# A change to a kernel

A Trainium2 kernel in Tile for eight cores. Each change is traced through the code before it is run; then its result is given, and at the end why.

## The inputs

From the reference program:

~~~python
kernel_name = 'mk_macaron_d1_jaxref_r8_542a7a'
_drawn_inputs = setup_float32
def setup_float32(seed: int=0):
    np.random.seed(seed)
    _w = jnp.asarray
    def _L0_attn_setup():
        import jax, jax.numpy as jnp
        import numpy as np
        B, L, D, H = (4, 128, 128, 16)
        HD = D // H
        MAX_LEN = 128
        SCALE = HD ** 0.5
        def _rel_idx(seq_len):
            r = jnp.arange(seq_len)
            dist = r[None, :] - r[:, None]
            return jnp.clip(dist, -MAX_LEN, MAX_LEN) + MAX_LEN
        key = jax.random.key(0)
        ks = jax.random.split(key, 7)
        sd = 1.0 / np.sqrt(D)
        x = jax.random.normal(ks[0], (B, L, D), dtype=jnp.float32)
        Wq = jax.random.normal(ks[1], (D, D), dtype=jnp.float32) * sd
        Wk = jax.random.normal(ks[2], (D, D), dtype=jnp.float32) * sd
        Wv = jax.random.normal(ks[3], (D, D), dtype=jnp.float32) * sd
        Wo = jax.random.normal(ks[4], (D, D), dtype=jnp.float32) * sd
        pek = jax.random.normal(ks[5], (2 * MAX_LEN + 1, HD), dtype=jnp.float32) / np.sqrt(HD)
        pev = jax.random.normal(ks[6], (2 * MAX_LEN + 1, HD), dtype=jnp.float32) / np.sqrt(HD)
        return {'x': x, 'Wq': Wq, 'Wk': Wk, 'Wv': Wv, 'Wo': Wo, 'pek': pek, 'pev': pev}
    _L0_attn_in = _L0_attn_setup()
    def _L0_ffn_setup():
        import jax, jax.numpy as jnp
        import numpy as np
        B, S, D = (4, 512, 128)
        DD = 4 * D
        N_EXPERTS = 8
        CAPACITY = 1.0
        LN_EPS = 1e-05
        key = jax.random.key(0)
        ks = jax.random.split(key, 8)
        s1 = 1.0 / np.sqrt(D)
        s2 = 1.0 / np.sqrt(DD)
        return {'x': jax.random.normal(ks[0], (B, S, D), jnp.float32), 'gate_w': jax.random.normal(ks[1], (N_EXPERTS, D), jnp.float32) * 0.02, 'ln_w': jnp.ones((D,), jnp.float32), 'ln_b': jnp.zeros((D,), jnp.float32), 'fc1s': jax.random.normal(ks[2], (N_EXPERTS, DD, D), jnp.float32) * s1, 'b1s': jax.random.normal(ks[3], (N_EXPERTS, DD), jnp.float32) * s1, 'fc2s': jax.random.normal(ks[4], (N_EXPERTS, D, DD), jnp.float32) * s2, 'b2s': jax.random.normal(ks[5], (N_EXPERTS, D), jnp.float32) * s2}
    _L0_ffn_in = _L0_ffn_setup()
    _d = {'L0_attn_x': _L0_attn_in['x'], 'L0_attn_Wq': _L0_attn_in['Wq'], 'L0_attn_Wk': _L0_attn_in['Wk'], 'L0_attn_Wv': _L0_attn_in['Wv'], 'L0_attn_Wo': _L0_attn_in['Wo'], 'L0_attn_pek': _L0_attn_in['pek'], 'L0_attn_pev': _L0_attn_in['pev'], 'L0_ffn_gate_w': _L0_ffn_in['gate_w'], 'L0_ffn_ln_w': _L0_ffn_in['ln_w'], 'L0_ffn_ln_b': _L0_ffn_in['ln_b'], 'L0_ffn_fc1s': _L0_ffn_in['fc1s'], 'L0_ffn_b1s': _L0_ffn_in['b1s'], 'L0_ffn_fc2s': _L0_ffn_in['fc2s'], 'L0_ffn_b2s': _L0_ffn_in['b2s']}
    _x0 = _d['L0_attn_x']
    _d['L0_attn_x'] = jax.random.normal(jax.random.fold_in(jax.random.key(0), 1), (16, 256, 128), dtype=_x0.dtype)
    del _x0
    return _d
def setup_float32(seed=0):
    import zlib
    import numpy as np
    out = dict(_drawn_inputs(seed))
    spreads = {'L0_ffn_ln_w': (1.0, 0.6), 'L0_ffn_ln_b': (0.0, 0.8)}
    factors = {'L0_ffn_b1s': 8.0, 'L0_ffn_b2s': 8.0}
    for name, (base, spread) in spreads.items():
        noise = np.random.default_rng([zlib.crc32(name.encode()), seed]).standard_normal(out[name].shape)
        drawn = base * np.exp(spread * noise) if base else spread * noise
        out[name] = jnp.asarray(drawn.astype(out[name].dtype))
    for name, factor in factors.items():
        out[name] = (out[name] * factor).astype(out[name].dtype)
    return out
def setup_inputs():
    return {k: jnp.asarray(v).astype(jnp.bfloat16) for k, v in setup_float32(0).items()}
~~~

## The kernel

This version passes the check below. Parts that the changes do not touch are left out, as marked.

~~~python
import numpy as np
import concourse.bass as bass
from concourse import mybir
F32 = mybir.dt.float32
F16 = mybir.dt.float16
BF = mybir.dt.bfloat16
ACT = mybir.ActivationFunctionType
ALU = mybir.AluOpType
AX = mybir.AxisListType
GROUPS = [list(range(8))]
EPS = 1e-5
ROUNDS = 6
WAYS = 17
STAGE = 3
CORES = ("core_a", "core_b", "hbm")
def input_shard_spec():
    return {
        "L0_attn_x": (CORES, None, None),
        "L0_ffn_fc1s": (CORES, None, None),
        "L0_ffn_fc2s": (CORES, None, None),
    }
class Ctx:
    pass
def bcast(ap, dim, n):
    return ap.unsqueeze(dim).broadcast_to(list(ap.shape[:dim]) + [n] + list(ap.shape[dim:]))
def setup(k):
    nc, tc, cst, stg, ps, ins = k.nc, k.tc, k.cst, k.stg, k.ps, k.ins
    k.x_sb = cst.tile([128, 4, 128], BF, name="x_sb")
    fc1n = stg.tile([128, 4, 128], BF, name="fc1n")
    fc2n = stg.tile([128, 512], BF, name="fc2n")
    gln = stg.tile([10, 128], BF, name="gln")
    b1n = stg.tile([8, 512], BF, name="b1n")
    b2n = stg.tile([8, 128], BF, name="b2n")
    wn = {n: stg.tile([128, 128], BF, name="n" + n) for n in ("Wq", "Wk", "Wv", "Wo")}
    ekn = stg.tile([128, 3, 2, 64], BF, name="ekn")
    k.pvn = pvn = stg.tile([128, 2048], BF, name="pvn")
# ... lines 37 to 46 left out
    tab = nc.dram_tensor("pe_tab", [2, 391, 8], BF)
# ... lines 48 to 51 left out
    k.idb = cst.tile([128, 128], BF, name="idb")
    nc.gpsimd.memset(k.idb[:], 0.0)
    nc.gpsimd.affine_select(k.idb[:], k.idb[:], pattern=[[-1, 128]], compare_op=ALU.not_equal, fill=1.0, base=0, channel_multiplier=1)
    k.idf = cst.tile([128, 128], F32, name="idf")
    nc.gpsimd.memset(k.idf[:], 0.0)
    nc.gpsimd.affine_select(k.idf[:], k.idf[:], pattern=[[-1, 128]], compare_op=ALU.not_equal, fill=1.0, base=0, channel_multiplier=1)
    k.blk = cst.tile([128, 128], F32, name="blk")
    nc.gpsimd.memset(k.blk[:], 1.0)
    bv = k.blk[:].rearrange("p (j s) -> p j s", s=8)
    nc.gpsimd.affine_select(bv, bv, pattern=[[-8, 16], [0, 8]], compare_op=ALU.is_ge, fill=0.0, base=0, channel_multiplier=1)
    nc.gpsimd.affine_select(bv, bv, pattern=[[8, 16], [0, 8]], compare_op=ALU.is_ge, fill=0.0, base=7, channel_multiplier=-1)
    hm = k.blk[:].rearrange("p (h s) -> p h s", s=8)[:, :, 0]
    k.hmr = stg.tile([128, 16], F32, name="hmr")
    nc.gpsimd.memset(k.hmr[:], 1.0)
    nc.gpsimd.affine_select(k.hmr[:], k.hmr[:], pattern=[[8, 16]], compare_op=ALU.is_ge, fill=0.0, base=-120, channel_multiplier=1)
    nc.gpsimd.affine_select(k.hmr[:], k.hmr[:], pattern=[[-8, 16]], compare_op=ALU.is_ge, fill=0.0, base=127, channel_multiplier=-1)
    jint = stg.tile([128, 1], mybir.dt.int32, name="jint")
    nc.gpsimd.iota(jint[:], pattern=[[0, 1]], base=8, channel_multiplier=1)
    k.onesf = cst.tile([128, 1], F32, name="onesf")
    nc.vector.memset(k.onesf[:], 1.0)
    k.mhalf = cst.tile([128, 8], F32, name="mhalf")
    nc.vector.memset(k.mhalf[:], -0.5)
    ones = stg.tile([128, 128], BF, name="ones")
    nc.vector.memset(ones[:], 1.0)
    k.ones1 = cst.tile([1, 128], F32, name="ones1")
    nc.vector.memset(k.ones1[:], 1.0)
    warm = stg.tile([1, 1], F32, name="warm")
    k.warm = warm
    nc.scalar.activation(warm[:], k.ones1[0:1, 0:1], ACT.Exp)
    xTp = ps.tile([128, 4, 128], BF, name="xTp", tag="mid")
    for i in range(4):
        nc.tensor.transpose(xTp[:, i, :], k.x_sb[:, i, :], k.idb[:])
    k.xT0 = cst.tile([128, 4, 128], BF, name="xT0")
    nc.scalar.copy(k.xT0[:], xTp[:])
    w1 = stg.tile([128, 512], BF, name="w1")
    w2 = stg.tile([128, 512], BF, name="w2")
    t1 = ps.tile([128, 4, 128], BF, name="t1", tag="mid")
# ... lines 89 to 91 left out
    gl = cst.tile([128, 10], F32, name="gl")
    k.gwB = cst.tile([128, 8], BF, name="gwB")
    k.gsum = cst.tile([128, 8], F32, name="gsum")
    k.gwT, k.lnT = gl[:, 0:8], gl[:, 8:10]
    def gate_consts():
        tg = ps.tile([128, 10], BF, name="tg", tag="sm")
        nc.tensor.transpose(tg[:], gln[:], k.idb[0:10, 0:10])
        nc.vector.tensor_copy(k.gwB[:], tg[:, 0:8])
        nc.vector.tensor_copy(gl[:], tg[:])
        gs = ps.tile([128, 8], F32, name="gs", tag="sm")
        nc.tensor.matmul(gs[:], lhsT=ones[:], rhs=k.gwB[:], start=True, stop=True)
        nc.vector.tensor_copy(k.gsum[:], gs[:])
    k.gate_consts = gate_consts
    def send1():
        cc, s1 = k.cc, k.sems.pop(0)
        i1 = cc.remote_dma_broadcast_einops(k.W1[:], w1[:], remote_sem=s1, repeat="R p f -> S p R f")
        cc.wait_inc(s1, i1, acquire=[k.W1[:]])
    k.send1 = send1
    def send2():
        t2 = ps.tile([128, 4, 128], BF, name="t2", tag="mid")
        f2 = fc2n[:].rearrange("d (p a) -> d a p", a=4)
        for a in range(4):
            nc.tensor.transpose(t2[:, a, :], f2[:, a, :], k.idb[:])
        nc.scalar.copy(w2[:], t2[:].rearrange("p a f -> p (a f)"))
        cc, s2 = k.cc, k.sems.pop(0)
        i2 = cc.remote_dma_broadcast_einops(k.W2[:], w2[:], remote_sem=s2, repeat="R p f -> S p R f")
        cc.wait_inc(s2, i2, acquire=[k.W2[:]])
    k.send2 = send2
    def tables():
        k.b16 = cst.tile([128, 16], F16, name="b16")
        nc.vector.tensor_copy(k.b16[:], hm)
        nc.vector.tensor_scalar(jint[:], jint[:], 3, None, op0=ALU.logical_shift_right)
        jf = stg.tile([128, 1], F32, name="jf")
        nc.vector.tensor_copy(jf[:], jint[:])
        k.jst = cst.tile([128, ROUNDS], F32, name="jst")
        for r in range(ROUNDS):
            nc.vector.tensor_scalar(k.jst[:, r:r + 1], jf[:], float(WAYS) ** -(r + 1), None, op0=ALU.mult)
    k.tables = tables
    def biases():
        k.b1T = cst.tile([128, 4, 8], F32, name="b1T")
        tb1 = ps.tile([128, 4, 8], BF, name="tb1", tag="mid")
        b1v = b1n[:].rearrange("e (p a) -> e a p", a=4)
        for a in range(4):
            nc.tensor.transpose(tb1[:, a, :], b1v[:, a, :], k.idb[0:8, 0:8])
        nc.vector.tensor_copy(k.b1T[:], tb1[:])
    k.biases = biases
    def tps(dst, src, rows, cols, tag="sm"):
        t = ps.tile([cols, rows], BF, name="tp", tag=tag)
        nc.tensor.transpose(t[:], src, k.idb[0:rows, 0:rows])
        nc.vector.tensor_copy(dst, t[:])
    k.im = stg.tile([32, 4], F32, name="im")
    k.rep = stg.tile([8, 32], BF, name="rep")
    def consts_x():
        nc.vector.tensor_reduce(k.im[:], k.idf[0:32, 0:32].rearrange("p (e i) -> p i e", i=4), axis=AX.X, op=ALU.max)
        nc.vector.tensor_copy(k.rep[:].rearrange("p (e i) -> p e i", i=4), bcast(k.idf[0:8, 0:8], 2, 4))
    k.consts_x = consts_x
    def consts_a():
        b2p = ps.tile([32, 128], F32, name="b2p", tag="sm")
        nc.tensor.matmul(b2p[:], lhsT=k.rep[:], rhs=b2n[:], start=True, stop=True)
        k.b2x = cst.tile([32, 4, 128], BF, name="b2x")
        nc.vector.tensor_tensor(k.b2x[:], bcast(b2p[:], 1, 4), bcast(k.im[:], 2, 128), op=ALU.mult)
    k.consts_a = consts_a
    def qkvo():
        k.WT = cst.tile([128, 4, 128], BF, name="WT")
        t = ps.tile([128, 4, 128], BF, name="tw", tag="sm")
        for j, n in enumerate(("Wq", "Wk", "Wv", "Wo")):
            nc.tensor.transpose(t[:, j, :], wn[n][:], k.idb[:])
        nc.vector.tensor_copy(k.WT[:], t[:])
        k.WqT, k.WkT, k.WvT, k.WoT = [k.WT[:, j, :] for j in range(4)]
    k.consts_q = qkvo
    def consts_m():
        k.mcol = cst.tile([128, 8], F32, name="mcol")
        nc.vector.tensor_reduce(k.mcol[:], hm.rearrange("p (c m) -> p m c", m=8), axis=AX.X, op=ALU.max)
        mr = stg.tile([128, 8], F32, name="mr")
        nc.vector.tensor_reduce(mr[:], k.hmr[:].rearrange("p (c m) -> p m c", m=8), axis=AX.X, op=ALU.max)
        k.mrev = cst.tile([128, 64], F32, name="mrev")
        nc.vector.tensor_copy(k.mrev[:].rearrange("p (q r) -> p q r", r=8), bcast(mr[:], 1, 8))
        k.bm = cst.tile([128, 2], F32, name="bm")
        nc.vector.tensor_reduce(k.bm[:], hm.rearrange("p (r b s) -> p b r s", b=2, s=2), axis=AX.XY, op=ALU.max)
        rbm = stg.tile([128, 8], F32, name="rbm")
        nc.vector.tensor_reduce(rbm[:], hm.rearrange("p (c s) -> p c s", s=2), axis=AX.X, op=ALU.max)
        hs = stg.tile([128, 16], F32, name="hs")
        nc.vector.tensor_reduce(hs[:], k.idf[:].rearrange("p (c h) -> p h c", h=16), axis=AX.X, op=ALU.max)
        k.SelZ = cst.tile([128, 8, 16, 8], BF, name="SelZ")
        k.WqR = cst.tile([128, 16, 8, 8], BF, name="WqR")
        nc.gpsimd.tensor_copy(k.WqR[:], bcast(k.WqT.rearrange("p (h d) -> p h d", d=8), 2, 8))
        hsb = stg.tile([128, 16, 8], BF, name="hsb")
        nc.gpsimd.tensor_copy(hsb[:], bcast(hs[:], 2, 8))
        k.hsb, k.rbm = hsb, rbm
    k.consts_m = consts_m
    def consts_z():
        nc.gpsimd.tensor_tensor(k.SelZ[:].rearrange("p c h d -> p c (h d)"), bcast(k.hsb[:].rearrange("p h d -> p (h d)"), 1, 8), bcast(k.rbm[:], 2, 128), op=ALU.mult)
    k.consts_z = consts_z
    def consts_b(after):
        nc.vector.tensor_copy(pvn[0:1, 0:1], after)
        for c in range(2):
            nc.sync.dma_start(out=ekn[:, :, c, :], in_=bass.AP(tensor=ta.tensor, offset=ta.offset, ap=[[8, 128], [1024, 3], [1, 64]]))
        nc.sync.dma_start(out=pvn[:], in_=bass.AP(tensor=ta.tensor, offset=ta.offset + 391 * 8 + 56, ap=[[8, 128], [1, 2048]]))
        k.wor = stg.tile([128, 8, 8, 16], BF, name="wor")
        nc.gpsimd.tensor_copy(k.wor[:], bcast(wn["Wo"][:].rearrange("o (h d) -> o d h", d=8), 2, 8))
        k.PVS = cst.tile([128, 64, 33], BF, name="PVS")
        nc.gpsimd.memset(k.PVS[:, :, 32:33], 1.0)
        k.V1 = cst.tile([128, 4, 16, 32], BF, name="V1")
        nc.gpsimd.memset(k.V1[:], 0.0)
    k.consts_b = consts_b
    def consts_p():
        nc.gpsimd.tensor_copy(k.PVS[:, :, 0:32], pvn[:].rearrange("p (c m) -> p c m", m=32))
    k.consts_p = consts_p
    def consts_c():
        k.EK = cst.tile([128, 384], BF, name="EK")
        t = ps.tile([128, 3, 128], BF, name="tek", tag="sm")
        for t_ in range(3):
            nc.tensor.transpose(t[:, t_, :], ekn[:, t_].rearrange("p c d -> p (c d)"), k.idb[:])
        nc.vector.tensor_copy(k.EK[:], t[:].rearrange("p t c -> p (t c)"))
    k.consts_c = consts_c
    k.WoZ = cst.tile([128, 8, 128], BF, name="WoZ")
    def consts_d(dq=0):
        t = ps.tile([128, 4, 128], BF, name="tz", tag="sm")
        for j in range(4):
            nc.tensor.transpose(t[:, j, :], k.wor[:, 4 * dq + j].rearrange("o c h -> o (c h)"), k.idb[:])
        nc.vector.tensor_copy(k.WoZ[:, 4 * dq:4 * dq + 4, :], t[:])
    k.consts_d = consts_d
    k.consts_e = lambda: consts_d(1)
def warm(k, n, tag="big"):
    t = k.ps.tile([128, 512], F32, name="warm", tag=tag)
    for _ in range(n):
        k.nc.tensor.matmul(t[:], lhsT=k.idb[:], rhs=k.xT0[:].rearrange("p i t -> p (i t)"), start=True, stop=True, skip_group_check=True)
def stats(k, x, two):
    nc, wk = k.nc, k.wk
    st = wk.tile([128, 4, 6], F32, name="bst", tag="bst")
    mv = wk.tile([128, 4, 2], F32, name="bmv", tag="bmv")
# ... lines 223 to 226 left out
    ve = wk.tile([128, 2, 4], F32, name="ve", tag="ve")
    nc.vector.tensor_scalar(ve[:, 0], mv[:, :, 1], EPS, None, op0=ALU.add)
    n = 1
    if two:
        nc.vector.scalar_tensor_tensor(ve[:, 1], ve[:, 0], EPS, mv[:, :, 1], op0=ALU.mult, op1=ALU.add)
        n = 2
    rs = wk.tile([128, 2, 4], F32, name="rs", tag="rs")
    for a in reversed(range(n)):
        nc.gpsimd.tensor_tensor(rs[:, a], ve[:, a], k.mhalf[:, 0:4], op=ALU.pow)
    return mv, rs
def ffn(k, x, xs, xT, xout, first):
    nc, tc, wk, ps = k.nc, k.tc, k.wk, k.ps
    mv, rs = stats(k, xs, True)
    if not first:
        k.nc.scalar.copy(x[:], xs[:])
    if first:
        k.send1()
        k.gate_consts()
    lg = ps.tile([128, 4, 8], F32, name="lg", tag="sm")
    for i in range(4):
        nc.tensor.matmul(lg[:, i, :], lhsT=xT[:, i, :], rhs=k.gwB[:] if first else k.gwT, start=True, stop=True)
    mg = wk.tile([128, 4, 8], F32, name="mg", tag="mg")
    warm(k, 3 if first else 4)
    nc.vector.tensor_tensor(mg[:], bcast(mv[:, :, 0], 2, 8), bcast(k.gsum[:], 1, 4), op=ALU.mult)
    nc.vector.tensor_tensor(mg[:], lg[:], mg[:], op=ALU.subtract)
    mx = wk.tile([128, 4], F32, name="mx", tag="mx")
    nc.vector.tensor_reduce(mx[:], mg[:], axis=AX.X, op=ALU.max)
    ex = wk.tile([128, 4, 8], F32, name="ex", tag="ex")
    nc.vector.tensor_tensor(ex[:], mg[:], bcast(mx[:], 2, 8), op=ALU.subtract)
    if first:
        k.biases()
        k.send2()
        warm(k, 3)
        k.tables()
    ab = wk.tile([128, 3, 4], F32, name="ab", tag="ab")
    nc.vector.scalar_tensor_tensor(ab[:, 2], mv[:, :, 0], -1.0, rs[:, 1], op0=ALU.mult, op1=ALU.mult)
    yn = wk.tile([128, 4, 128], BF, name="yn", tag="yn")
    tpy = ps.tile([128, 512], BF, name="tpy", tag="mid")
    for i in range(4):
        if i % 2 == 0:
            nc.vector.tensor_scalar(yn[:, i, :], x[:, i, :], mv[:, i, 0:1], rs[:, 1, i:i + 1], op0=ALU.subtract, op1=ALU.mult)
        else:
            nc.scalar.activation(yn[:, i, :], x[:, i, :], ACT.Identity, scale=rs[:, 1, i:i + 1], bias=ab[:, 2, i:i + 1])
    for i in (0, 2, 1, 3):
        nc.tensor.transpose(tpy[:, i * 128:(i + 1) * 128], yn[:, i, :], k.idb[:])
    nc.vector.tensor_tensor(ex[:], ex[:], bcast(rs[:, 0], 2, 8), op=ALU.mult)
    nc.scalar.activation(ex[:], ex[:], ACT.Exp)
    nc.scalar.activation(k.warm[:], k.ones1[0:1, 0:1], ACT.Gelu_apprx_tanh)
    yT = wk.tile([128, 512], BF, name="yT", tag="yT")
    nc.vector.tensor_scalar(yT[:], tpy[:], k.lnT[:, 0:1], k.lnT[:, 1:2], op0=ALU.mult, op1=ALU.add)
    sm = wk.tile([128, 4], F32, name="sm_", tag="sm_")
    nc.vector.tensor_reduce(sm[:], ex[:], axis=AX.X, op=ALU.add)
    nc.vector.reciprocal(sm[:], sm[:])
    p = wk.tile([128, 8, 4], F32, name="p", tag="p")
    nc.vector.tensor_tensor(p[:], ex[:].rearrange("p i e -> p e i"), bcast(sm[:], 1, 8), op=ALU.mult)
    sr = wk.tile([128, 512], F32, name="sr", tag="sr")
    cn = wk.tile([128, ROUNDS], F16, name="cn", tag="cn")
    n = wk.tile([128, ROUNDS], F32, name="n", tag="n")
    ljs = wk.tile([128, ROUNDS], F32, name="ljs", tag="ljs")
    w = wk.tile([128, 8, 4], F32, name="w", tag="w")
    wT = wk.tile([32, 128], BF, name="wT", tag="wT")
    def compare(r):
        jk = wk.tile([128, 512], BF, name="jk", tag="jk")
        nc.vector.tensor_scalar(jk[:], sr[:], th[:, r:r + 1], None, op0=ALU.is_ge, op1=ALU.add, accum_out=cn[:, r:r + 1])
        if r + 1 < ROUNDS:
            nc.vector.tensor_tensor(ljs[:, r:r + 1], lo[:, r:r + 1], k.jst[:, r + 1:r + 2], op=ALU.add)
    def spread():
        nc.sync.dma_start(out=sr[:], in_=bass.AP(tensor=rcv[:, :].tensor, offset=rcv[:, :].offset, ap=[[0, 16], [512, 8], [1, 512]]))
    def count(r):
        step = float(WAYS) ** -(r + 1)
        c = ps.tile([128, 16], F32, name="c", tag="sm")
        nc.tensor.matmul(c[:], lhsT=cn[:, r:r + 1].broadcast_to([128, 128]), rhs=k.b16[:], start=True, stop=True)
        ge = wk.tile([128, 16], F32, name="ge", tag="ge")
        nc.vector.tensor_scalar(ge[:], c[:], 511.5, None, op0=ALU.is_ge, op1=ALU.add, accum_out=n[:, r:r + 1])
        if r + 1 < ROUNDS:
            nc.vector.tensor_scalar(th[:, r + 1:r + 2], n[:, r:r + 1], step, ljs[:, r:r + 1], op0=ALU.mult, op1=ALU.add)
        nc.vector.tensor_scalar(lo[:, r + 1:r + 2], n[:, r:r + 1], step, lo[:, r:r + 1], op0=ALU.mult, op1=ALU.add)
        if r + 1 < ROUNDS:
            compare(r + 1)
        else:
            inc = cc.remote_dma_broadcast_einops(tr[:], lo[0:1, ROUNDS:ROUNDS + 1], remote_sem=st, repeat="R p c -> S p (R c)")
            cc.wait_inc(st, inc, acquire=[tr[:]])
    def weigh():
        tb = ps.tile([128, 8], F32, name="tb", tag="sm")
        nc.tensor.matmul(tb[:], lhsT=k.ones1[:], rhs=tr[:], start=True, stop=True)
        nc.vector.tensor_tensor(w[:], p[:], bcast(tb[:], 2, 4), op=ALU.is_ge)
        nc.vector.tensor_tensor(w[:], w[:], p[:], op=ALU.mult)
    def weigh_t():
        wTp = ps.tile([32, 128], F32, name="wTp", tag="sm")
        nc.tensor.transpose(wTp[:], w[:].rearrange("p e i -> p (e i)"), k.idf[:])
        nc.vector.tensor_copy(wT[:], wTp[:])
    oe = wk.tile([128, 8, 4, 128], BF, name="oe", tag="oe")
    os = wk.tile([128, 8, 4, 128], BF, name="os", tag="os")
    wb = [bcast(w[:, e, :], 2, 128) for e in range(8)]
    hs, hT, o = {}, {}, {}
    def up(u):
        e, f = u // 2, u % 2
        if u:
            h = ps.tile([128, 2, 512], F32, name="h", tag="big")
            hs[u] = [h[:, j, :] for j in range(2)]
        else:
            hs[u] = [ps.tile([128, 512], F32, name="h", tag="mid")[:] for _ in range(2)]
        for j in range(2):
            a = 2 * f + j
            nc.tensor.matmul(hs[u][j], lhsT=k.W1[:, e, 128 * a:128 * a + 128], rhs=yT[:], start=True, stop=True)
    def gelu(u):
        e, f = u // 2, u % 2
        if f == 0:
            hT[e] = wk.tile([128, 4, 512], BF, name="hT", tag="hT", bufs=3)
        for j in range(2):
            a = 2 * f + j
            nc.scalar.activation(hT[e][:, a, :], hs[u][j], ACT.Gelu_apprx_tanh, bias=k.b1T[:, a, e:e + 1])
    def down(u):
        e, f = u // 2, u % 2
        if f == 0:
            o[e] = ps.tile([128, 4, 128], F32, name="o", tag="mid")[:]
        for j in range(2):
            a = 2 * f + j
            for i in range(4):
                nc.tensor.matmul(o[e][:, i, :], lhsT=hT[e][:, a, i * 128:(i + 1) * 128], rhs=k.W2[:, e, 128 * a:128 * a + 128],
                                 start=(a == 0 and i == 0), stop=(a == 3), skip_group_check=True)
    def gather(e):
        nc.tensor.matmul(acc[:], lhsT=k.idb[:], rhs=os[:, e].rearrange("p i d -> p (i d)"), start=False, stop=False, skip_group_check=True)
    at = k.slots[0 if first else 1]
    up(0)
    pTp = ps.tile([32, 128], F32, name="pTp", tag="sm")
    nc.tensor.transpose(pTp[:], p[:].rearrange("p e i -> p (e i)"), k.idf[:])
    pT = wk.tile([32, 128], F32, name="pT", tag="pT")
# ... lines 355 to 358 left out
    cc.wait_inc(sa, inc, acquire=[rcv[:, :]])
    nc.vector.tensor_scalar(ab[:, 0], rs[:, 0], 0.5, 1.0, op0=ALU.mult, op1=ALU.add)
    nc.vector.scalar_tensor_tensor(ab[:, 1], mv[:, :, 0], -0.5, rs[:, 0], op0=ALU.mult, op1=ALU.mult)
    lo = wk.tile([128, ROUNDS + 1], F32, name="lo", tag="lo")
    th = wk.tile([128, ROUNDS + 1], F32, name="th", tag="th")
    nc.vector.memset(lo[:, 0:1], 0.0)
    nc.vector.tensor_copy(th[:, 0:1], k.jst[:, 0:1])
    base = wk.tile([128, 4, 128], F32, name="base", tag="base")
    for i in range(4):
        nc.gpsimd.tensor_scalar(base[:, i, :], x[:, i, :], ab[:, 0, i:i + 1], ab[:, 1, i:i + 1], op0=ALU.mult, op1=ALU.add)
    if first:
        k.consts_b(pT[0:1, 0:1])
    up(1)
    warm(k, 4, "sm")
    for u in range(16):
        gelu(u)
        if u + 2 < 16:
            up(u + 2)
        for ev in at.get(u, ()):
            if ev == "s":
                spread()
            elif ev == "k":
                compare(0)
            elif ev == "w":
                weigh()
                for e in range(5):
                    (nc.gpsimd if e < 2 else nc.vector).tensor_tensor(os[:, e], oe[:, e], wb[e], op=ALU.mult)
            elif ev == "t":
                weigh_t()
            elif isinstance(ev, str):
                getattr(k, "consts_" + ev)()
            else:
                count(ev)
        if u == 15:
            acc = ps.tile([128, 512], F32, name="acc", tag="sm")
            nc.tensor.matmul(acc[:], lhsT=wT[:], rhs=k.b2x[:].rearrange("p i d -> p (i d)"), start=True, stop=False, skip_group_check=True)
            gather(2)
            gather(3)
            gather(0)
        down(u)
        e = u // 2
        if u % 2 and e < 6:
            nc.vector.tensor_copy(oe[:, e], o[e])
        if u == (14 if first else 13):
            nc.vector.tensor_tensor(os[:, 6], o[6], wb[6], op=ALU.mult)
    for e in (5,):
        for i in range(4):
            nc.scalar.activation(os[:, e, i], oe[:, e, i], ACT.Copy, scale=w[:, e, i:i + 1])
    if first:
        nc.scalar.activation(k.warm[:], hT[7][0:1, 3, 0:1], ACT.Exp)
    for e in (4, 6, 1, 5):
        gather(e)
    for t in range(2):
        nc.vector.tensor_tensor(os[:, 7, 2 * t:2 * t + 2], o[7][:, 2 * t:2 * t + 2], wb[7][:, 2 * t:2 * t + 2], op=ALU.mult)
        nc.tensor.matmul(acc[:, 256 * t:256 * t + 256], lhsT=k.idb[:], rhs=os[:, 7, 2 * t:2 * t + 2].rearrange("p i d -> p (i d)"), start=False, stop=True, skip_group_check=True)
    av = acc[:].rearrange("p (i d) -> p i d", i=4)
    for t in range(2):
        nc.vector.scalar_tensor_tensor(xout[:, 2 * t:2 * t + 2], av[:, 2 * t:2 * t + 2], 0.5, base[:, 2 * t:2 * t + 2], op0=ALU.mult, op1=ALU.add)
def attention(k, x, x2T):
    nc, wk, ps = k.nc, k.wk, k.ps
    mv, rs = stats(k, x, False)
    x1p = ps.tile([128, 4, 128], F32, name="x1p", tag="sm")
    for i in range(4):
        nc.tensor.transpose(x1p[:, i, :], x[:, i, :], k.idf[:])
    x1T = wk.tile([128, 4, 128], F32, name="x1T", tag="x1T")
    nc.scalar.copy(x1T[:], x1p[:])
    warm(k, 6)
    nb = wk.tile([128, 4], F32, name="nb", tag="nb")
    nc.vector.scalar_tensor_tensor(nb[:], mv[:, :, 0], -1.0, rs[:, 0], op0=ALU.mult, op1=ALU.mult)
    xb = wk.tile([128, 4, 128], BF, name="xb", tag="yn")
    for i in range(4):
        if i % 2 == 0:
            nc.vector.tensor_scalar(xb[:, i, :], x[:, i, :], mv[:, i, 0:1], rs[:, 0, i:i + 1], op0=ALU.subtract, op1=ALU.mult)
        else:
            nc.scalar.activation(xb[:, i, :], x[:, i, :], ACT.Identity, scale=rs[:, 0, i:i + 1], bias=nb[:, i:i + 1])
    tpx = ps.tile([128, 4, 128], BF, name="tpa", tag="sm")
    for i in (0, 2, 1, 3):
        nc.tensor.transpose(tpx[:, i, :], xb[:, i, :], k.idb[:])
    xT = wk.tile([128, 512], BF, name="xT", tag="yT")
# ... lines 438 to 442 left out
    qp = ps.tile([128, 2, 256], F32, name="qp", tag="sm")
    QT = wk.tile([128, 2, 256], BF, name="QT", tag="QT")
    KT = wk.tile([128, 2, 256], BF, name="KT", tag="KT")
# ... lines 446 to 448 left out
    QX = wk.tile([128, 256, 2, 8], BF, name="QX", tag="QX")
    xu = xT[:].rearrange("d (b u q) -> d u q b", b=2, u=4)
    gq = {}
    def qx_mm(u):
        if u == 0:
            t = ps.tile([128, 8, 64, 2], F32, name="gq", tag="big")
            gq[u] = [t[:, 0:4], t[:, 4:8]]
        else:
            gq[u] = [ps.tile([128, 4, 64, 2], F32, name="gq", tag="mid")[:] for _ in range(2)]
        for h in range(8):
            for c in range(2):
                nc.tensor.matmul(gq[u][h // 4][64 * c:64 * c + 64, h % 4], lhsT=k.WqR[:, 8 * c + h].rearrange("p r d -> p (r d)"), rhs=xu[:, u],
                                 start=True, stop=True, skip_group_check=True, tile_position=(0, 64 * c))
    def qx(u, hh):
        dst = QX[:, 64 * u:64 * u + 64, :, 4 * hh:4 * hh + 4].rearrange("p q b h -> p h q b")
        nc.vector.tensor_tensor(dst, gq[u][hh], bcast(bcast(k.mrev[:], 1, 4), 3, 2), op=ALU.mult)
    QH = k.QH[:].rearrange("p (f h b q) -> p f h b q", f=2, h=8, b=2)
    def head(f, h, eng):
        src = QT[:, f].rearrange("p (b q) -> p b q", b=2)
        if eng == "v":
            nc.vector.tensor_scalar(QH[:, f, h], src, k.mcol[:, h:h + 1], None, op0=ALU.mult)
        elif eng == "p":
            nc.gpsimd.tensor_tensor(QH[:, f, h], src, bcast(bcast(k.mcol[:, h:h + 1], 1, 2)[:, :, 0], 2, 128), op=ALU.mult)
        else:
            nc.scalar.activation(QH[:, f, h], src, ACT.Copy, scale=k.mcol[:, h:h + 1])
    qx_mm(0)
    kp = ps.tile([128, 2, 256], F32, name="kp", tag="sm")
# ... lines 476 to 490 left out
    P = {}
    for half in range(2):
        for kt in range(half + 1):
            P[half, kt] = wk.tile([128, 128, 32], BF, name="P%d%d" % (half, kt), tag="P", bufs=3)
    units = [(u, kt, t) for u in range(4) for kt in reversed(range(u // 2 + 1)) for t in range(2)]
    Ss = {}
    def scores(n):
        u, kt, t = units[n]
        q0 = 64 * u + 32 * t
        Ss[n] = S = ps.tile([128, 2, 512], F32, name="S", tag="big")
        Sc = S[:].rearrange("p c (q b h) -> p c b q h", b=2, h=8)
        for b in range(2):
            for c in range(2):
                nc.tensor.matmul(Sc[:, c, b], lhsT=KTv[64 * c:64 * c + 64, kt, b],
                                 rhs=QH[64 * c:64 * c + 64, u // 2, :, b, q0 % 128:q0 % 128 + 32].rearrange("p h q -> p q h"),
                                 start=(b == 0), stop=False, skip_group_check=True, tile_position=(64 * c, 0))
        for j in range(4):
            q = q0 + 8 * j
            w0 = 128 * kt - q + 255
            for c in range(2):
                nc.tensor.matmul(S[:, c, 128 * j:128 * j + 128], lhsT=k.EK[64 * c:64 * c + 64, w0:w0 + 128],
                                 rhs=QX[64 * c:64 * c + 64, q:q + 8].rearrange("p q b h -> p (q b h)"), start=False, stop=True,
                                 skip_group_check=True, tile_position=(64 * c, 0))
    def exps(n):
        u, kt, t = units[n]
        half = u // 2
        qh = 64 * (u % 2) + 32 * t
        Pt = P[half, kt][:, qh:qh + 32, :]
        nc.scalar.activation(Pt.rearrange("p q (b c h) -> p c (q b) h", b=2, c=2), Ss[n][:].rearrange("p c (x h) -> p c x h", h=8), ACT.Exp, scale=float(8.0 ** -0.5))
        if kt == half:
            nc.gpsimd.affine_select(Pt, Pt, pattern=[[1, 32], [0, 32]], compare_op=ALU.is_ge, fill=0.0, base=qh, channel_multiplier=-1)
    OT = wk.tile([128, 2, 256], BF, name="OT", tag="OT")
    Rl = wk.tile([128, 8, 8, 2, 8], BF, name="Rl", tag="Rl")
    rrm = wk.tile([128, 8, 2, 8], F32, name="rrm", tag="rrm")
    rr = wk.tile([128, 64], F32, name="rr", tag="rr")
    rh = wk.tile([128, 2, 64], BF, name="rh", tag="rh")
    R, Rs, O, rc, rcs = {}, {}, {}, {}, {}
    def relv(u, a, kts=None):
        half = u // 2
        kts = range(half, -1, -1) if kts is None else kts
        if (u, a) not in R:
            R[u, a] = ps.tile([128, 8, 33], F32, name="R", tag="mid")
        for j in range(8):
            q4 = 16 * u + 8 * a + j
            q1 = q4 % 32
            for kt in kts:
                nc.tensor.matmul(R[u, a][:, j, :], lhsT=P[half, kt][:, 4 * q1:4 * q1 + 4, :].rearrange("p r c -> p (r c)"),
                                 rhs=k.PVS[:, 63 - q4 + 32 * kt, :], start=(j == 0 and kt == half), stop=(kt == 0), skip_group_check=True)
    def relv_rec(u, check=None):
        sl = slice(16 * u, 16 * u + 16)
        for a in range(2):
            nc.vector.reciprocal(rr[:, 16 * u + 8 * a:16 * u + 8 * a + 8], R[u, a][:, :, 32])
        c = check() if check else None
        nc.vector.tensor_copy(rh[:, 0, sl], rr[:, sl])
        nc.vector.tensor_tensor(rh[:, 1, sl], rr[:, sl], rh[:, 0, sl], op=ALU.subtract)
        return c
    def relv_mul(u, a):
        s8 = slice(16 * u + 8 * a, 16 * u + 8 * a + 8)
        src, eng = R[u, a], nc.vector
        if (u, a) in Rs:
            src, eng = Rs[u, a], nc.gpsimd
        eng.tensor_tensor(rrm[:, 2 * u + a], bcast(rr[:, s8], 1, 2), bcast(k.bm[:], 2, 8), op=ALU.mult)
        for r in range(4):
            pr = slice(32 * r, 32 * r + 32)
            v = src[pr, :, 8 * (3 - r):8 * (3 - r) + 8].rearrange("p q m -> p m q")
            eng.tensor_tensor(Rl[pr, 2 * u + a], bcast(v, 2, 2), bcast(rrm[pr, 2 * u + a], 1, 8), op=ALU.mult)
    def relv_copy(u, a):
        Rs[u, a] = wk.tile([128, 8, 33], F32, name="Rs", tag="Rs", bufs=2)
        nc.scalar.copy(Rs[u, a][:], R[u, a][:])
    def relv_out(u):
        relv_rec(u)
        relv_mul(u, 0)
        relv_mul(u, 1)
    def content(half, kts=None, bs=range(2)):
        if half not in O:
            O[half] = ps.tile([128, 2, 128], F32, name="O", tag="sm")
        for kt in (range(half, -1, -1) if kts is None else kts):
            for b in bs:
                for h in range(4):
                    for g in range(4):
                        nc.tensor.matmul(O[half][32 * g:32 * g + 32, b, :], lhsT=k.V1[:, 2 * b + kt, 4 * g + h, :], rhs=P[half, kt][:, :, 16 * b + 4 * g + h],
                                         start=(b == 0 and h == 0 and kt == half), stop=(h == 3 and kt == 0), skip_group_check=True, tile_position=(0, 32 * g))
    def content_rec(half, b):
        if half not in rc:
            rc[half] = ps.tile([128, 2, 32, 4], F32, name="rc", tag="sm")
        for r in range(4):
            for t in range(2):
                nc.tensor.matmul(rc[half][:, b, :, r], lhsT=k.SelZ[:, 2 * r + b].rearrange("p h d -> p (h d)"), rhs=rh[:, t, 32 * half:32 * half + 32],
                                 start=(t == 0), stop=(t == 1), skip_group_check=True)
    def content_rcs(half, eng):
        rcs[half] = wk.tile([128, 2, 128], F32, name="rcs", tag="rcs", bufs=2)
        eng(rcs[half][:], rc[half][:].rearrange("p b q r -> p b (q r)"))
    def content_out(half):
        nc.vector.tensor_tensor(OT[:, :, 128 * half:128 * half + 128], O[half][:], rcs[half][:], op=ALU.mult)
    def values():
        vp = ps.tile([128, 4, 128], F32, name="vp", tag="sm")
        for t in range(4):
            nc.tensor.matmul(vp[:, t, :], lhsT=xT[:, 128 * t:128 * t + 128], rhs=k.WvT, start=True, stop=True)
        vv = vp[:].rearrange("p t (g h d) -> p t g h d", g=4, h=4)
        V4 = k.V1[:].rearrange("p t (g h) m -> p t g h m", h=4)
        for h in range(4):
            nc.vector.tensor_copy(V4[:, :, :, h, 8 * h:8 * h + 8], vv[:, :, :, h, :])
    def heads1():
        for h in range(8):
            head(1, h, "p" if h < 2 else "v")
    after = {
        1: [lambda: qx(1, 0), lambda: qx(1, 1), lambda: qx_mm(2), heads1, lambda: qx(2, 0), lambda: qx(2, 1)],
        4: [lambda: qx_mm(3), lambda: qx(3, 0), lambda: qx(3, 1)],
        5: [values],
        6: [lambda: relv(0, 0), lambda: relv(0, 1), lambda: relv_out(0)],
        7: [lambda: content(0, bs=range(1))],
        8: [lambda: content(0, bs=range(1, 2))],
        9: [lambda: relv(1, 0), lambda: relv(1, 1), lambda: relv_out(1)],
        10: [lambda: relv(2, 0), lambda: content_rec(0, 0), lambda: relv(2, 1), lambda: relv_copy(2, 1), lambda: relv_out(2), lambda: content_rec(0, 1), lambda: content_rcs(0, nc.vector.tensor_copy), lambda: content_out(0)],
        11: [lambda: content(1, [1]), lambda: relv(3, 1, [1]), lambda: relv(3, 0, [1])],
    }
    scores(0)
    scores(1)
    for f in after[1]:
        f()
    for n in range(12):
        exps(n)
        if n == 10:
            relv(3, 0, [0])
        if n + 2 < 12:
            scores(n + 2)
            for f in after.get(n + 2, ()):
                f()
    relv(3, 1, [0])
    def check():
        ok = wk.tile([128, 2, 64], BF, name="ok", tag="ok")
        oks = wk.tile([128, 2], F32, name="oks", tag="oks")
        nc.vector.tensor_scalar(ok[:, 0], rr[:], 2.0 ** -100, None, op0=ALU.is_ge, op1=ALU.add, accum_out=oks[:, 0:1])
        nc.vector.tensor_scalar(ok[:, 1], rr[:], 2.0 ** 60, None, op0=ALU.is_le, op1=ALU.add, accum_out=oks[:, 1:2])
        return oks
    oks = relv_rec(3, check)
    relv_copy(3, 1)
    content(1, [0], range(1))
    bad = wk.tile([1, 2], F32, name="bad", tag="bad")
    k.flag = wk.tile([1, 1], mybir.dt.int32, name="flag", tag="flag")
    okp = ps.tile([1, 2], F32, name="okp", tag="big")
    nc.tensor.matmul(okp[:], lhsT=k.onesf[:], rhs=oks[:], start=True, stop=True)
    content(1, [0], range(1, 2))
    nc.vector.tensor_scalar(bad[:], okp[:], 8191.5, None, op0=ALU.is_lt)
    nc.vector.tensor_tensor(k.flag[:], bad[:, 0:1], bad[:, 1:2], op=ALU.add)
    for b in range(2):
        content_rec(1, b)
    content_rcs(1, nc.scalar.copy)
    guarded(k, xT, OT, O[1], rcs[1], rr, Rl, [R[3, 0], Rs[3, 1]])
    relv_mul(3, 1)
    content_out(1)
    relv_mul(3, 0)
    warm(k, 2)
    OTv = OT[:].rearrange("p b (q r) -> p r b q", r=4)
    ys = [ps.tile([128, 2, 512], F32, name="y", tag="big") for _ in range(2)]
# ... lines 646 to 652 left out
    xo = ps.tile([128, 4, 128], F32, name="xo", tag="sm")
# ... lines 654 to 658 left out
def guarded(k, xT, OT, O1, rc, rr, Rl, Rs):
    nc, tc, wk, ps = k.nc, k.tc, k.wk, k.ps
    qkv = nc.dram_tensor("sl_qkv", [3, 256, 256], BF)
    oT = nc.dram_tensor("sl_o", [256, 256], BF)
    sk = nc.dram_tensor("sl_s", [2, 128, 512], F32)
    pk = nc.dram_tensor("sl_p", [2, 128, 512], BF)
    ska, pka = sk[:, :, :], pk[:, :, :]
    bad = nc.values_load(k.flag[:], min_val=0, max_val=2)
    with tc.If(bad > 0):
        zero = wk.tile([128, 512], BF, name="zero", tag="zero")
        nc.vector.memset(zero[:], 0.0)
        for h in range(2):
            nc.sync.dma_start(out=pk[h], in_=zero[:])
        for t, W in enumerate((k.WqT, k.WkT, k.WvT)):
            pr = ps.tile([128, 512], F32, name="pr", tag="big")
            nc.tensor.matmul(pr[:], lhsT=W, rhs=xT[:], start=True, stop=True)
            sb = wk.tile([128, 2, 256], BF, name="sb", tag="sb", bufs=2)
            nc.vector.tensor_copy(sb[:], pr[:].rearrange("p (b q) -> p b q", b=2))
            nc.sync.dma_start(out=qkv[t].rearrange("(b p) q -> p b q", b=2), in_=sb[:])
        with tc.For_i(0, 32, 1) as i:
            t3 = wk.tile([8, 3, 256], BF, name="t3", tag="t3")
            nc.sync.dma_start(out=t3[:], in_=qkv[:, bass.ds(i * 8, 8), :].rearrange("t d q -> d t q"))
            vt = ps.tile([128, 2, 8], BF, name="vt", tag="big")
            for kt in range(2):
                nc.tensor.transpose(vt[:, kt], t3[:, 2, 128 * kt:128 * kt + 128], k.idb[0:8, 0:8])
            vk = wk.tile([128, 2, 8], BF, name="vk", tag="vk")
            nc.vector.tensor_copy(vk[:], vt[:])
            os = wk.tile([8, 256], BF, name="os8", tag="os8")
            for f in range(2):
                S = ps.tile([128, 2, 256], F32, name="S2", tag="big")
                q8 = t3[:, 0, 128 * f:128 * f + 128]
                nc.tensor.matmul(S[:, 0], lhsT=q8, rhs=k.EK[0:8, 7:263], start=True, stop=True, skip_group_check=True)
                nc.tensor.matmul(S[:, 1], lhsT=q8, rhs=t3[:, 1, :], start=True, stop=True, skip_group_check=True)
                rl = wk.tile([128, 512], F32, name="rl", tag="rl")
                nc.vector.memset(rl[:, 256:512], 0.0)
                nc.vector.tensor_copy(rl[:, 0:256], S[:, 0])
                nc.sync.dma_start(out=sk[f], in_=rl[:])
                sc = wk.tile([128, 256], F32, name="sc", tag="sc")
                nc.sync.dma_start(out=sc[:], in_=bass.AP(tensor=ska.tensor, offset=ska.offset + 65536 * f + 255 - 128 * f, ap=[[511, 128], [1, 256]]))
                nc.vector.tensor_tensor(sc[:], sc[:], S[:, 1], op=ALU.add)
                nc.gpsimd.affine_select(sc[:], sc[:], pattern=[[-1, 256]], compare_op=ALU.is_ge, fill=-1e37, base=128 * f, channel_multiplier=1)
                mx = wk.tile([128, 4], F32, name="mx2", tag="mx2")
                nc.vector.tensor_reduce(mx[:, 0:1], sc[:], axis=AX.X, op=ALU.max)
                nc.vector.tensor_scalar(sc[:], sc[:], mx[:, 0:1], None, op0=ALU.subtract)
                p = wk.tile([128, 256], F32, name="p2", tag="p2")
                nc.scalar.activation(p[:], sc[:], ACT.Exp, scale=float(8.0 ** -0.5), accum_out=mx[:, 1:2])
                nc.vector.reciprocal(mx[:, 2:3], mx[:, 1:2])
                pb = wk.tile([128, 256], BF, name="pb", tag="pb")
                nc.vector.tensor_scalar(pb[:], p[:], mx[:, 2:3], None, op0=ALU.mult)
                nc.sync.dma_start(out=bass.AP(tensor=pka.tensor, offset=pka.offset + 65536 * f + 255 - 128 * f, ap=[[511, 128], [1, 256]]), in_=pb[:])
                pj = wk.tile([128, 256], BF, name="pj", tag="pj")
                nc.sync.dma_start(out=pj[:], in_=pk[f, :, 0:256])
                pt = ps.tile([128, 4, 128], BF, name="pt", tag="big")
                for j in range(2):
                    nc.tensor.transpose(pt[:, j], pb[:, 128 * j:128 * j + 128], k.idb[:])
                    nc.tensor.transpose(pt[:, 2 + j], pj[:, 128 * j:128 * j + 128], k.idb[:])
                pts = wk.tile([128, 4, 128], BF, name="pts", tag="pts")
                nc.vector.tensor_copy(pts[:], pt[:])
                o = ps.tile([8, 128], F32, name="o8", tag="big")
                for j, lt in enumerate((vk[:, 0], vk[:, 1], k.pvn[:, 0:8], k.pvn[:, 1024:1032])):
                    nc.tensor.matmul(o[:], lhsT=lt, rhs=pts[:, j], start=(j == 0), stop=(j == 3))
                nc.vector.tensor_copy(os[:, 128 * f:128 * f + 128], o[:])
            nc.sync.dma_start(out=oT[bass.ds(i * 8, 8), :], in_=os[:])
        ot = wk.tile([128, 2, 256], BF, name="ot", tag="ot")
        nc.sync.dma_start(out=ot[:], in_=oT[:, :].rearrange("(b p) q -> p b q", b=2))
        nc.vector.tensor_copy(OT[:, :, 0:128], ot[:, :, 0:128])
        nc.vector.tensor_copy(O1[:], ot[:, :, 128:256])
        nc.vector.memset(rc[:], 1.0)
        nc.vector.memset(rr[:], 0.0)
        nc.vector.memset(Rl[:], 0.0)
        for R in Rs:
            nc.vector.memset(R[:], 0.0)
def kernel(tc, ins, outs):
    nc = tc.nc
    k = Ctx()
    k.nc, k.tc, k.ins = nc, tc, ins
    with (
        tc.tile_pool(name="cst", bufs=1) as cst,
        tc.tile_pool(name="stg", bufs=1) as stg,
        tc.tile_pool(name="wk", bufs=1) as wk,
        tc.tile_pool(name="ps", bufs=2, space=bass.MemoryType.PSUM) as ps,
    ):
        k.cst, k.stg, k.wk, k.ps = cst, stg, wk, ps
        k.W1 = cst.tile([128, 8, 512], BF, name="W1")
        k.W2 = cst.tile([128, 8, 512], BF, name="W2")
        k.rcv = [nc.dram_tensor("rcv%d" % t, [8, 512], F32) for t in range(2)]
        k.tr = [cst.tile([1, 8], F32, name="tr%d" % t) for t in range(2)]
        every = [cst.tile([128, 8, 256], BF, name="every%d" % t) for t in range(2)]
        x1 = cst.tile([128, 4, 128], F32, name="x1")
        x2 = cst.tile([128, 4, 128], F32, name="x2")
        x2T = cst.tile([128, 4, 128], F32, name="x2T")
        x3 = cst.tile([128, 4, 128], BF, name="x3")
        k.QH = cst.tile([128, 4096], BF, name="QH")
        outsb = [k.W1[:], k.W2[:], every[0][:], every[1][:]] + [t[:, :] for t in k.rcv + k.tr]
        ET = mybir.EngineType
        four = {ET.Pool, ET.PE, ET.DVE, ET.Activation}
        k.slots = [
            {0: ["s"], 1: ["q"], 2: ["m"], 4: ["k"], 5: [0, "p"], 6: [1], 7: ["c", "x"], 8: [2], 9: [3], 10: ["d", "z", "a"], 11: [4], 12: [5], 13: ["e"], 14: ["w"], 15: ["t"]},
            {0: ["s"], 3: ["k"], 4: [0], 5: [1], 7: [2], 8: [3], 10: [4], 11: [5], 13: ["w"], 14: ["t"]},
        ]
        with tc.collective(replica_groups=GROUPS, shared_outs=outsb, sems=8) as cc, tc.manual_schedule(engines=four):
            k.cc, k.sems = cc, list(cc.sems)
            setup(k)
            ffn(k, k.x_sb, k.x_sb, k.xT0, x1, True)
            if STAGE >= 2:
                xo = attention(k, x1, x2T)
                if STAGE == 2:
                    nc.scalar.copy(x2[:], xo[:])
            if STAGE >= 3:
                ffn(k, x2, xo, x2T, x3, False)
            else:
                nc.vector.tensor_copy(x3[:], (x1 if STAGE == 1 else x2)[:])
            sf = k.sems[-2:]
            for t in range(2):
# ... lines 773 to 775 left out
        for t in range(2):
            of = bass.AP(tensor=oa.tensor, offset=oa.offset + 256 * t, ap=[[512, 128], [65536, 8], [1, 256]])
            for q in range(2):
                (nc.sync if q % 2 else nc.scalar).dma_start(out=of[:, 4 * q:4 * q + 4], in_=every[t][:, 4 * q:4 * q + 4])
~~~

## The check

Each version is built for the chip and then run in the instruction-level simulator with its race detector on. The run must end, and the outputs must be finite and agree with the reference within bounds. A version can fail by a data race, a semaphore race, a deadlock, NaN or inf, wrong values, a read of memory that it has not written, or a refusal by the build. The simulator fills memory that was never written with NaN and refuses most reads of bytes that still belong to an earlier tile. Tile gives a tile its slot at its first write; tiles of one tag take their slots in the order in which the code first writes them, while other ready work may be reordered; a deadlock over slots is found when the kernel is built. The race detector takes semaphore waits and drains, with what follows from them, as order. Queue order serves between TensorE's matmuls and transposes, except in the row-tile case below; on another engine it does not order a compute instruction's write after an earlier compute instruction's read, whatever the distance. It also counts as data races, when nothing orders them, two engines on one PSUM bank and 32-partition quadrant, reads included; two matmuls from different row tiles of one tiling mode into one bank and quadrant; and two Pool instructions in which different Q7 cores both read or both write the same 16 partitions, the cores being counted from each operand's start partition. A wait on an engine's compute instruction covers its earlier compute instructions. Most reads of SBUF or PSUM bytes last written under another tensor's name are refused, padding included.

## Change 1, to the kernel above

~~~diff
--- before.py
+++ after.py
@@ -381,10 +381,12 @@
                 compare(0)
             elif ev == "w":
                 weigh()
-                for e in range(5):
+                for e in range(3):
                     (nc.gpsimd if e < 2 else nc.vector).tensor_tensor(os[:, e], oe[:, e], wb[e], op=ALU.mult)
             elif ev == "t":
                 weigh_t()
+                for e in (3, 4):
+                    nc.vector.tensor_tensor(os[:, e], oe[:, e], wb[e], op=ALU.mult)
             elif isinstance(ev, str):
                 getattr(k, "consts_" + ev)()
             else:
@@ -399,7 +401,7 @@
         e = u // 2
         if u % 2 and e < 6:
             nc.vector.tensor_copy(oe[:, e], o[e])
-        if u == (14 if first else 13):
+        if u == 14:
             nc.vector.tensor_tensor(os[:, 6], o[6], wb[6], op=ALU.mult)
     for e in (5,):
         for i in range(4):
@@ -548,14 +550,14 @@
         s8 = slice(16 * u + 8 * a, 16 * u + 8 * a + 8)
         src, eng = R[u, a], nc.vector
         if (u, a) in Rs:
-            src, eng = Rs[u, a], nc.gpsimd
+            src, eng = Rs[u, a], nc.gpsimd if a else nc.vector
         eng.tensor_tensor(rrm[:, 2 * u + a], bcast(rr[:, s8], 1, 2), bcast(k.bm[:], 2, 8), op=ALU.mult)
         for r in range(4):
             pr = slice(32 * r, 32 * r + 32)
             v = src[pr, :, 8 * (3 - r):8 * (3 - r) + 8].rearrange("p q m -> p m q")
             eng.tensor_tensor(Rl[pr, 2 * u + a], bcast(v, 2, 2), bcast(rrm[pr, 2 * u + a], 1, 8), op=ALU.mult)
     def relv_copy(u, a):
-        Rs[u, a] = wk.tile([128, 8, 33], F32, name="Rs", tag="Rs", bufs=2)
+        Rs[u, a] = wk.tile([128, 8, 33], F32, name="Rs", tag="Rs", bufs=4)
         nc.scalar.copy(Rs[u, a][:], R[u, a][:])
     def relv_out(u):
         relv_rec(u)
@@ -563,7 +565,7 @@
         relv_mul(u, 1)
     def content(half, kts=None, bs=range(2)):
         if half not in O:
-            O[half] = ps.tile([128, 2, 128], F32, name="O", tag="sm")
+            O[half] = ps.tile([128, 2, 128], F32, name="O", tag="big" if half else "sm")
         for kt in (range(half, -1, -1) if kts is None else kts):
             for b in bs:
                 for h in range(4):
@@ -601,8 +603,7 @@
         7: [lambda: content(0, bs=range(1))],
         8: [lambda: content(0, bs=range(1, 2))],
         9: [lambda: relv(1, 0), lambda: relv(1, 1), lambda: relv_out(1)],
-        10: [lambda: relv(2, 0), lambda: content_rec(0, 0), lambda: relv(2, 1), lambda: relv_copy(2, 1), lambda: relv_out(2), lambda: content_rec(0, 1), lambda: content_rcs(0, nc.vector.tensor_copy), lambda: content_out(0)],
-        11: [lambda: content(1, [1]), lambda: relv(3, 1, [1]), lambda: relv(3, 0, [1])],
+        11: [lambda: content_rec(0, 0), lambda: content_rec(0, 1), lambda: relv(2, 0), lambda: relv(2, 1), lambda: relv_rec(2)],
     }
     scores(0)
     scores(1)
@@ -610,13 +611,19 @@
         f()
     for n in range(12):
         exps(n)
-        if n == 10:
-            relv(3, 0, [0])
         if n + 2 < 12:
             scores(n + 2)
             for f in after.get(n + 2, ()):
                 f()
-    relv(3, 1, [0])
+    relv_copy(2, 0)
+    relv_copy(2, 1)
+    content_rcs(0, nc.vector.tensor_copy)
+    relv_mul(2, 0)
+    relv_mul(2, 1)
+    content(1, [1])
+    relv(3, 0)
+    relv(3, 1)
+    content_out(0)
     def check():
         ok = wk.tile([128, 2, 64], BF, name="ok", tag="ok")
         oks = wk.tile([128, 2], F32, name="oks", tag="oks")
@@ -670,7 +677,7 @@
         for h in range(2):
             nc.sync.dma_start(out=pk[h], in_=zero[:])
         for t, W in enumerate((k.WqT, k.WkT, k.WvT)):
-            pr = ps.tile([128, 512], F32, name="pr", tag="big")
+            pr = ps.tile([128, 512], F32, name="pr", tag="sm")
             nc.tensor.matmul(pr[:], lhsT=W, rhs=xT[:], start=True, stop=True)
             sb = wk.tile([128, 2, 256], BF, name="sb", tag="sb", bufs=2)
             nc.vector.tensor_copy(sb[:], pr[:].rearrange("p (b q) -> p b q", b=2))
@@ -678,14 +685,14 @@
         with tc.For_i(0, 32, 1) as i:
             t3 = wk.tile([8, 3, 256], BF, name="t3", tag="t3")
             nc.sync.dma_start(out=t3[:], in_=qkv[:, bass.ds(i * 8, 8), :].rearrange("t d q -> d t q"))
-            vt = ps.tile([128, 2, 8], BF, name="vt", tag="big")
+            vt = ps.tile([128, 2, 8], BF, name="vt", tag="sm")
             for kt in range(2):
                 nc.tensor.transpose(vt[:, kt], t3[:, 2, 128 * kt:128 * kt + 128], k.idb[0:8, 0:8])
             vk = wk.tile([128, 2, 8], BF, name="vk", tag="vk")
             nc.vector.tensor_copy(vk[:], vt[:])
             os = wk.tile([8, 256], BF, name="os8", tag="os8")
             for f in range(2):
-                S = ps.tile([128, 2, 256], F32, name="S2", tag="big")
+                S = ps.tile([128, 2, 256], F32, name="S2", tag="sm")
                 q8 = t3[:, 0, 128 * f:128 * f + 128]
                 nc.tensor.matmul(S[:, 0], lhsT=q8, rhs=k.EK[0:8, 7:263], start=True, stop=True, skip_group_check=True)
                 nc.tensor.matmul(S[:, 1], lhsT=q8, rhs=t3[:, 1, :], start=True, stop=True, skip_group_check=True)
@@ -708,13 +715,13 @@
                 nc.sync.dma_start(out=bass.AP(tensor=pka.tensor, offset=pka.offset + 65536 * f + 255 - 128 * f, ap=[[511, 128], [1, 256]]), in_=pb[:])
                 pj = wk.tile([128, 256], BF, name="pj", tag="pj")
                 nc.sync.dma_start(out=pj[:], in_=pk[f, :, 0:256])
-                pt = ps.tile([128, 4, 128], BF, name="pt", tag="big")
+                pt = ps.tile([128, 4, 128], BF, name="pt", tag="sm")
                 for j in range(2):
                     nc.tensor.transpose(pt[:, j], pb[:, 128 * j:128 * j + 128], k.idb[:])
                     nc.tensor.transpose(pt[:, 2 + j], pj[:, 128 * j:128 * j + 128], k.idb[:])
                 pts = wk.tile([128, 4, 128], BF, name="pts", tag="pts")
                 nc.vector.tensor_copy(pts[:], pt[:])
-                o = ps.tile([8, 128], F32, name="o8", tag="big")
+                o = ps.tile([8, 128], F32, name="o8", tag="sm")
                 for j, lt in enumerate((vk[:, 0], vk[:, 1], k.pvn[:, 0:8], k.pvn[:, 1024:1032])):
                     nc.tensor.matmul(o[:], lhsT=lt, rhs=pts[:, j], start=(j == 0), stop=(j == 3))
                 nc.vector.tensor_copy(os[:, 128 * f:128 * f + 128], o[:])
@@ -753,7 +760,7 @@
         ET = mybir.EngineType
         four = {ET.Pool, ET.PE, ET.DVE, ET.Activation}
         k.slots = [
-            {0: ["s"], 1: ["q"], 2: ["m"], 4: ["k"], 5: [0, "p"], 6: [1], 7: ["c", "x"], 8: [2], 9: [3], 10: ["d", "z", "a"], 11: [4], 12: [5], 13: ["e"], 14: ["w"], 15: ["t"]},
+            {0: ["s"], 1: ["q", "x"], 2: ["m"], 3: ["a"], 4: ["k", "d"], 5: [0, "p"], 6: [1], 7: ["c", "e"], 8: [2], 9: [3], 10: ["z"], 11: [4], 12: [5], 14: ["w"], 15: ["t"]},
             {0: ["s"], 3: ["k"], 4: [0], 5: [1], 7: [2], 8: [3], 10: [4], 11: [5], 13: ["w"], 14: ["t"]},
         ]
         with tc.collective(replica_groups=GROUPS, shared_outs=outsb, sems=8) as cc, tc.manual_schedule(engines=four):
~~~

### Trace

1. The hunks, in order.
 - ffn, event "w": products for e = 3, 4 leave "w" and join "t", after `weigh_t()`; buffers `oe`, `os`, `w`.
 - ffn: the product `os[:, 6]` of the second call moves from u = 13 to u = 14; PSUM tag "mid" (`o[6]`).
 - `relv_mul`: engine for a copied `Rs` is Pool for a = 1, Vector for a = 0. `relv_copy`: tag "Rs" goes from 2 to 4 slots, 1056 B each.
 - `content`: `O[1]` moves from "sm" to "big".
 - `after`: entry 10 goes, entry 11 gets new contents; `relv(2)`, `content_rec(0)`, `relv_rec(2)` move to 11, and the rest to after the loop.
 - Loop tail: copies of R[2,0] and R[2,1], `content_rcs(0)`, `relv_mul(2)`, `content(1,[1])`, whole `relv(3,*)`, `content_out(0)`.
 - `guarded`: five PSUM tiles move from "big" to "sm".
 - `k.slots[0]`: x to 1, a to 3, d to 4, e to 7.

2. ffn products. Is `os[:, 3]` written before `gather(3)`? Events of u run before `if u == 15:`. In the first call "t" is at 15, so Vector gets the wT copy, then os 3 and os 4, and only then does the code write `gather(2)`, `gather(3)`, `gather(0)`. In the second call "t" is at 14. `oe[:, 3]` and `oe[:, 4]` come from u = 7 and u = 9. `w` comes from `weigh()` one event earlier. `gather(4)` follows the loop. Vector waits here only for the wTp transpose, which is earlier on the TensorE queue than the acc matmuls, so no cycle forms.

3. `os[:, 6]` at u = 14 in the second call. The two "mid" slots then hold o[5] and o[6], and `down(14)` first writes o[7]. Does it need o[6] released? It takes o[5]'s slot, freed by `nc.vector.tensor_copy(oe[:, e], o[e])` at u = 11. o[6] was completed by down(13), and its product is emitted before the last gathers, which include `gather(6)`. Both values are ready.

4. The constants. Old set: q, m, p, c, x, d, z, a, e; new set is the same nine, each once.
 - x (u = 1) writes `k.im` and `k.rep`; a (u = 3) reads them and `b2n`. `b2x` is first read at u = 15.
 - d (u = 4) reads `k.wor`, which `consts_b` writes on Pool before the loop; e (u = 7) reads its second half. That Pool copy waits for `wn["Wo"]` and for earlier Pool work only.
 - "sm" slots in order: tw, b2p, tz, then c of count(0). Each is evacuated by a Vector instruction. At u = 4 the order on Vector is compare(0), then the tz copy. compare(0) waits on the `sr` DMA, issued at u = 0 after the exchange, and not on tz or later TensorE work. c can use b2p's slot, freed at u = 3. The exchange's send is in left-out lines, before the loop; no hunk touches it.

5. "mid" in attention. R[1,0] and R[1,1] are released by `relv_out(1)` under entry 9. R[2,0] and R[2,1] come under entry 11, at n = 9. Are their probabilities ready? Units 4 to 7 are u = 2, and exps(4..7) have been issued, so P[1,1] and P[1,0] rows 0–63 are there. R[3,0] and R[3,1] then need R[2,*] freed. Their readers are `relv_rec(2)` on Vector and the two `relv_copy` on ScalarE; `relv_mul(2, a)` takes `src` from Rs, since `(u, a) in Rs` now holds for both. The copies wait on TensorE work issued earlier, and relv(3,0) is later on TensorE. The chain is acyclic. Reciprocal and copy read one bank from two engines; Tile orders same-bank accesses within a tensor.

6. Accumulation in whole `relv(3, a)`: j = 0, kt = 1 has start, clearing the bank bits; j = 0, kt = 0 adds; j = 1, kt = 1 finds bits clear and overwrites; and so to j = 7. The Trainium skill's page on PSUM states this rule for a matmul without `first_mm`. All 33 columns of every j get written.

7. "big" after the loop. S[10] and S[11] hold both slots. O[1] takes S[10]'s after exps(10), okp S[11]'s after exps(11). `content(1,[1])` has start for b = 0, h = 0 in each quadrant g, covering all four; b = 1 overwrites clear columns. Then okp is released by `bad`, the warm tile uses that slot, and the y tiles need O[1] released by `content_out(1)`, emitted before `warm(k, 2)`. Could scores' row tiles share a bank with O[1]'s matmuls at one time? The wait on exps(10) separates them. The y matmuls lie in lines left out, after the releases shown.

8. "sm" in attention. vp goes early, O[0] comes at 7, rc[0] at 11 in vp's slot. `content_rcs(0)` frees rc[0] before rc[1] is written, and `content_out(0)` frees O[0]. In `guarded`, rc[1] has been copied by `content_rcs(1, nc.scalar.copy)` and O[1] is in "big", so both "sm" slots are free. pr and S2 are 2048 B, pt 1024 B, vt and o8 smaller: each fits the one-bank slot. In one trip vt, S2, pt, o8, S2, pt, o8 are each read out by Vector before the second next needs a slot.

9. Engines in `relv_mul`. For (2,0) Vector reads `Rs[pr]` and `rrm[pr]`, both starting at 32r, so the two SBUF inputs share a quadrant as the Vector page advises. For (2,1) Pool reads SBUF only. Pool cores count from the operand's start: at r = 1 core 0 reads rrm partitions 32–47, written by core 2. That is a true dependency on rrm, and Tile emits its wait. The next `relv_mul` group on Pool is relv_mul(3,1), beyond `guarded`. Between (2,1) and that block no affine_select falls.

10. Remaining data. `rh` columns 0–31 are written by `relv_rec(0)` and `relv_rec(1)` before entry 11's content_rec(0,*). `rr` has all 64 columns before `check`. Rs uses three of four slots; growth is 2112 B, small. `content(1,[0])` needs exps 6, 7, 10, 11, all issued. OT's first half is written by `content_out(0)` before `guarded`, which overwrites it only in its branch.

11. Forecast: no fault is met in the printed lines. The riskiest new access is O[1] in the "big" tag across `guarded`; it is closed by the move of the five guarded tiles to "sm" and by `content_out(1)` standing before `warm(k, 2)` and the y tiles. The left-out output lines keep some doubt. The version should pass.

Verdict before the run: it passes the check (chance of passing: 87 in 100).

### Result

The version passed the check.

## Why change 1 passed

A near version deadlocked:

~~~text
concourse.bass_interp.DeadlockException: Deadlock detected!
Tile vt_1399 (needed by I-1385, BassTileLoopBlock from kernel.py::685) is waiting for a slot of tag 'big' of pool 'ps' (bufs=2); only 1 of that tag's slots is held (by O_1216), but this control-flow block can't start until as many are free as its body uses.
If the tiles on a line above must be live at the same time, raise bufs= for their tag or give some of them another tag.
Core 0, ins I-1481, InstDMACopy from kernel.py::730 deadlocked waiting for instruction I-1479, InstDMACopy from kernel.py::728 to complete in instruction I-1481
[cut]
~~~

From that version to this one:

~~~diff
--- before.py
+++ after.py
@@ -678,5 +678,5 @@
             nc.sync.dma_start(out=pk[h], in_=zero[:])
         for t, W in enumerate((k.WqT, k.WkT, k.WvT)):
-            pr = ps.tile([128, 512], F32, name="pr", tag="big")
+            pr = ps.tile([128, 512], F32, name="pr", tag="sm")
             nc.tensor.matmul(pr[:], lhsT=W, rhs=xT[:], start=True, stop=True)
             sb = wk.tile([128, 2, 256], BF, name="sb", tag="sb", bufs=2)
@@ -686,5 +686,5 @@
             t3 = wk.tile([8, 3, 256], BF, name="t3", tag="t3")
             nc.sync.dma_start(out=t3[:], in_=qkv[:, bass.ds(i * 8, 8), :].rearrange("t d q -> d t q"))
-            vt = ps.tile([128, 2, 8], BF, name="vt", tag="big")
+            vt = ps.tile([128, 2, 8], BF, name="vt", tag="sm")
             for kt in range(2):
                 nc.tensor.transpose(vt[:, kt], t3[:, 2, 128 * kt:128 * kt + 128], k.idb[0:8, 0:8])
@@ -693,5 +693,5 @@
             os = wk.tile([8, 256], BF, name="os8", tag="os8")
             for f in range(2):
-                S = ps.tile([128, 2, 256], F32, name="S2", tag="big")
+                S = ps.tile([128, 2, 256], F32, name="S2", tag="sm")
                 q8 = t3[:, 0, 128 * f:128 * f + 128]
                 nc.tensor.matmul(S[:, 0], lhsT=q8, rhs=k.EK[0:8, 7:263], start=True, stop=True, skip_group_check=True)
@@ -716,5 +716,5 @@
                 pj = wk.tile([128, 256], BF, name="pj", tag="pj")
                 nc.sync.dma_start(out=pj[:], in_=pk[f, :, 0:256])
-                pt = ps.tile([128, 4, 128], BF, name="pt", tag="big")
+                pt = ps.tile([128, 4, 128], BF, name="pt", tag="sm")
                 for j in range(2):
                     nc.tensor.transpose(pt[:, j], pb[:, 128 * j:128 * j + 128], k.idb[:])
@@ -722,5 +722,5 @@
                 pts = wk.tile([128, 4, 128], BF, name="pts", tag="pts")
                 nc.vector.tensor_copy(pts[:], pt[:])
-                o = ps.tile([8, 128], F32, name="o8", tag="big")
+                o = ps.tile([8, 128], F32, name="o8", tag="sm")
                 for j, lt in enumerate((vk[:, 0], vk[:, 1], k.pvn[:, 0:8], k.pvn[:, 1024:1032])):
                     nc.tensor.matmul(o[:], lhsT=lt, rhs=pts[:, j], start=(j == 0), stop=(j == 3))
~~~

The place most likely to break is the pool tag of `O[1]` across `guarded`. The change puts it in PSUM tag "big", `tag="big" if half else "sm"`, and it is still live there: `guarded` takes `O[1]` as an argument and writes it in its branch, and `content_out(1)` reads it only afterwards. So one of the two "big" slots is held while the `tc.If` and its `tc.For_i` stand.

The near version left the five guarded tiles in "big". Its message states the rule: a control-flow block cannot start until as many slots of a tag are free as its body uses. It names the tile `vt_1399`, the tag 'big' with bufs=2, and the holder `O_1216`. The loop body needs two slots, one was held, and the holder's release comes only after the block: a cycle.

This version writes `tag="sm"` for `pr`, `vt`, `S`, `pt` and `o`. The "sm" tag is empty by then: `content_rcs(0, nc.vector.tensor_copy)` and `content_out(0)` release `rc[0]` and `O[0]`, and `content_rcs(1, nc.scalar.copy)` stands before `guarded(`, so `rc[1]` has been read out. The PSUM tiles made inside the block use no "big" slot at all. In the kernel before the change, `O[1]` was itself in "sm", which kept "big" clear for the block.

On a chip. No chip run of this version is shown, and a pass in the simulator leaves that open.

The trace in hindsight. The forecast was right. Steps 7 and 8 decided it: step 8 finds `rc[1]` copied, O[1] in "big" and "both "sm" slots are free", and step 11 names O[1] across `guarded` as the riskiest access, closed by the move of the five tiles. The trace did not state that the whole block waits for its slots; the message supplies that. Step 8's "vt, S2, pt, o8, S2, pt, o8" recounts to the seven tiles of one trip, and the 2112 B of step 10 is two more slots of 1056 B. Step 7 rested partly on left-out y lines, and step 4 on the left-out exchange; the pass settles both doubts for the simulator only.

To carry over. When a change keeps a tile live across a Tile `If` or `For_i`, count for each pool tag the slots held at the block's start and the slots its body uses: the block must find its full number free, apart from slots that its own tiles already hold, so new tiles inside it need a tag with enough free slots, such as one that nothing live still fills.
